# A change to a kernel

A Trainium2 kernel in raw Bass. Each change is traced through the code before it is run; then its result is given, and at the end why.

## The inputs

From the reference program:

~~~python
kernel_name = 'mk_gnn_preln_d4_gnn_r8_d1b5dc'
~~~

The reference program's inputs, by name, type and shape:

~~~text
x: float32 [384, 1024]
src: int32 [6144]
dst: int32 [6144]
edge_type_5: int32 [6144]
edge_type_8: int32 [6144]
edge_weight: float32 [6144]
L0_gnn_edge_type_weights: float32 [4]
L0_gnn_wq: float32 [1024, 1024]
L0_gnn_bq: float32 [1024]
L0_gnn_wk: float32 [1024, 1024]
L0_gnn_bk: float32 [1024]
L0_gnn_wv: float32 [1024, 1024]
L0_gnn_bv: float32 [1024]
L0_gnn_wiq: float32 [1024, 1024]
L0_gnn_biq: float32 [1024]
L0_gnn_wik: float32 [1024, 1024]
L0_gnn_bik: float32 [1024]
L0_gnn_wiv: float32 [1024, 1024]
L0_gnn_biv: float32 [1024]
L0_gnn_wo: float32 [1024, 1024]
L0_gnn_bo: float32 [1024]
L1_gnn_weight: float32 [8, 1024, 1024]
L1_gnn_root: float32 [1024, 1024]
L1_gnn_bias: float32 [1024]
L1_gnn_w_gate: float32 [2048, 1024]
L1_gnn_b_gate: float32 [1024]
L2_gnn_W_self0: float32 [1024, 1024]
L2_gnn_W_neigh0: float32 [1024, 1024]
L2_gnn_b0: float32 [1024]
L2_gnn_W_self1: float32 [1024, 1024]
L2_gnn_W_neigh1: float32 [1024, 1024]
L2_gnn_b1: float32 [1024]
L3_gnn_bias: float32 [1024]
~~~

## The kernel

This version passes the check below. Parts that the changes do not touch are left out, as marked.

~~~python
from contextlib import ExitStack
import concourse.bass as bass
from concourse import mybir
ALU = mybir.AluOpType
ACT = mybir.ActivationFunctionType
AX = mybir.AxisListType
F32 = mybir.dt.float32
F32R = mybir.dt.float32r
BF16 = mybir.dt.bfloat16
I32 = mybir.dt.int32
I16 = mybir.dt.int16
U16 = mybir.dt.uint16
P = 128
RING = 4
EPS = 1e-5
MASKED = -1e30
def need(eng, sem, value):
    if not (isinstance(value, int) and value <= 0):
        eng.wait_ge(sem, value)
# ... lines 20 to 26 left out
def build(nc, x, src, dst, et5, et8, ew, etw, wq, bq, wk, bk, wv, bv, wiq, biq, wik, bik, wiv, biv,
          wo, bo, rel_w, root, bias1, w_gate, b_gate, w_self0, w_neigh0, b0, w_self1, w_neigh1, b1,
          bias3, out):
    N, D = x.shape
    E = src.shape[0]
    R = rel_w.shape[0]
    H = 16
    DH = D // H
    NT = N // P
    KT = D // P
    EC = E // P
# ... lines 38 to 47 stand in the diff
        def sb(name, shape, dt, scope=ctx):
            return scope.enter_context(nc.sbuf_tensor(name, shape, dt))
        def sem(name):
            return ctx.enter_context(nc.semaphore(name))
        xres = sb("xres", [P, NT, D], F32)
        ident = sb("ident", [P, P], F32)
        ones_r = sb("ones_r", [P, P], F32R)
        counts16 = sb("counts16", [P, CELLS, N], U16)
# ... lines 56 to 61 stand in the diff
        stats = sb("stats", [P, NT, 2, 6], F32)
        mv = sb("mv", [P, NT, 2], F32)
# ... lines 64 to 67 left out
        raw = [sb(f"raw{i}", [P, D], F32) for i in range(RING)]
        whi = [sb(f"whi{i}", [P, KT, P], F32R) for i in range(RING)]
        wlo = [sb(f"wlo{i}", [P, KT, P], F32R) for i in range(RING)]
        whi_row = [w[:, :, :].rearrange("p k n -> p (k n)") for w in whi]
        wlo_row = [w[:, :, :].rearrange("p k n -> p (k n)") for w in wlo]
# ... lines 73 to 103 stand in the diff
        with ExitStack() as scope:
            sb("places_0_1", [P, 2, 2, KT, N], F32R, scope)
            pt = [sb(f"pt_{s}", [P, 2, NT, N], F32R, scope) for s in ("hi", "lo")]
# ... lines 107 to 117 left out
        with ExitStack() as scope:
            h = sb("h", [P, NT, D], F32, scope)
            h_row = [sb(f"h_row_{s}", [P, NT, D], F32R, scope) for s in ("hi", "lo")]
# ... lines 121 to 123 left out
            rel_r = sb("rel_r", [P, NT, N], F32R, scope)
            cnt = sb("cnt", [P, N], F32, scope)
# ... lines 126 to 139 stand in the diff
            v_turned v_hi v_lo
# ... lines 141 to 143 left out
            row_hi row_lo rel_ready agg_ready agg_read mean_hi mean_lo
# ... lines 145 to 147 left out
        S = {n: sem(n) for n in names}
# ... lines 149 to 164 left out
        M_CREDIT = 2
# ... lines 166 to 172 stand in the diff
        def hold(eng):
            eng.sem_inc(S["held_vec"] if eng is nc.vector else S["held_pool"], 1)
# ... lines 175 to 180 left out
        def _(sp_):
            sp_.dma_start(e_in[:, 0, :], src.rearrange("(c p) -> c p", p=P)).then_inc(S["edges_in"], 16)
            sp_.dma_start(e_in[:, 1, :], dst.rearrange("(c p) -> c p", p=P)).then_inc(S["edges_in"], 16)
            sp_.dma_start(e_in[:, 2, :], et5.rearrange("(c p) -> c p", p=P)).then_inc(S["edges_in"], 16)
            sp_.dma_start(e_in[:, 3, :], et8.rearrange("(c p) -> c p", p=P)).then_inc(S["edges_in"], 16)
# ... lines 186 to 241 left out
            for nt in range(NT):
                sp_.wait_ge(S["out_based"], nt + 1)
                sp_.dma_start(out.rearrange("(t p) d -> p t d", p=P)[:, nt, N:D],
                              u[:, nt, N:D]).then_inc(S["out_stored"], 16)
# ... lines 246 to 250 left out
        @block.tensor
# ... lines 252 to 297 stand in the diff
                    mm = pe.transpose(ps[:, 6 + y % 2, P * nt:P * nt + P],
                                      source[:, nt, P * f:P * f + P], ident[:, :])
                mm.then_inc(S["turned"], 1)
            def turn_weight(g, j):
                pe.wait_ge(raw_in[j % RING], use_of_slot(g, j))
                need(pe, S["w_lo"], g * KT + (j - 1))
                for k in range(KT):
                    mm = pe.transpose(ps[:, 2 + 2 * (j % 2) + k // 4, P * (k % 4):P * (k % 4) + P],
                                      raw[j % RING][:, P * k:P * k + P], ident[:, :])
                mm.then_inc(S["weight_turned"], 1)
            def column_tile(g, j, a):
                pe.wait_ge(S["w_lo"], g * KT + (j + 1))
                i = 0
                for k in range(KT):
                    for stationary, moving in ((whi, 0), (whi, 1), (wlo, 0)):
                        mm = pe.matmul(ps[:, j % 2, 0:N], stationary[j % RING][:, k, :],
                                       acts[:, a, moving, k, :], start=i == 0, stop=i == 3 * KT - 1)
# ... lines 315 to 327 stand in the diff
                    pe.wait_ge(S["out_lo"], g * KT + (j - 1 + O_CREDIT))
# ... lines 329 to 334 stand in the diff
            pe.wait_ge(S["out_lo"], O_CREDIT + 6 * KT)
            pe.wait_ge(S["w_lo"], T_WO + 2)
            for m in range(NT):
                for s in range(2):
                    need(pe, (S["v_hi"], S["v_lo"])[s], m)
                    for f in range(KT):
                        mm = pe.transpose(ps[:, 2 + 2 * s + f // 4, P * (f % 4):P * (f % 4) + P],
                                          acts[:, 2, s, f, P * m:P * m + P].bitcast(F32), ident[:, :])
                    mm.then_inc(S["v_turned"], 1)
            pe.wait_ge(S["v_hi"], NT)
            pe.wait_ge(S["v_lo"], NT)
            def scores(i, o):
                pe.wait_ge(q_staged[o % 2], i * 32 + 16 * (o // 2 + 1))
                for nt in range(NT):
                    need(pe, S["scores_read"], (i * 4 + (o - 1)) * NT + (nt + 1))
                    for n, (a, c) in enumerate(((0, 0), (0, 1), (1, 0))):
                        mm = pe.matmul(ps[:, nt, 0:N], q_st[:, a, o % 2, P * nt:P * nt + P],
# ... lines 352 to 391 left out
            def turn_y(j):
                pe.wait_ge(S["y_evacuated"], j + 1)
                need(pe, S["y_added"], j - 1)
                for nt in range(NT):
                    mm = pe.transpose(ps[:, 6 + j % 2, P * nt:P * nt + P],
                                      y_t[:, j % 2, P * nt:P * nt + P], ident[:, :])
                mm.then_inc(S["y_turned"], 1)
            for j in range(KT):
                if j + 2 < KT:
                    turn_weight(6, j + 2)
                need(pe, S["y_evacuated"], j - 1)
                column_tile(6, j, 0)
# ... lines 404 to 409 stand in the diff
                    if bank_free:
                        bank_free(nt)
                    for a, weight in ((0, whi_row), (0, wlo_row), (1, whi_row)):
                        for f in range(2):
                            mm = pe.matmul(ps[:, 2 * nt + f, :], stationary[a][:, k, P * nt:P * nt + P],
                                           weight[slot][:, HALF * f:HALF * f + HALF],
                                           start=first and a == 0 and weight is whi_row,
                                           stop=last and a == 1, skip_group_check=True)
                    if last and nt < NT - 1:
                        mm.then_inc(S["sum_ready"], 1)
                mm.then_inc(S["w_used"], 1)
            def start_relation(q, edges, a6):
                a6()
                for s in range(NT):
                    mm = pe.matmul(ps[:, 6, 0:N], ones_r[:, :], edges[:, s, :], start=s == 0, stop=s == NT - 1)
                mm.then_inc(S["agg_ready"], 1)
                sum_edges(q, edges, 0)
            def sum_edges(q, edges, k):
# ... lines 428 to 430 left out
                for s in range(NT):
                    for a in range(2):
                        mm = pe.matmul(ps[:, 7 - k % 2, 0:N], h_row[a][:, s, P * k:P * k + P],
# ... lines 434 to 497 left out
            for nt in range(NT):
                i = 0
                for k in range(NT):
                    for a, w in ((0, 0), (0, 1), (1, 0)):
                        mm = pe.matmul(ps[:, nt, 0:N], h_t[a][:, k, P * nt:P * nt + P], w3[w][:, k, :],
# ... lines 503 to 506 left out
        def _(act):
            link = Chain(act, S["act_chain"])
# ... lines 509 to 511 left out
            def key_rows(q):
                act.dma_start(key_i[:, 0, :], src[q * (E // 4):(q + 1) * (E // 4)].partition_broadcast(P))\
                   .then_inc(S["key_rows_in"], 16)
                act.dma_start(key_i[:, 1, :], dst[q * (E // 4):(q + 1) * (E // 4)].partition_broadcast(P))\
                   .then_inc(S["key_rows_in"], 16)
            key_rows(0)
            act.wait_ge(S["sp_max"], 1)
            act.activation(sp[:, 3, :], sp[:, 2, :], ACT.Exp, scale=-1.0).then_inc(S["sp_exp"], 1)
            act.wait_ge(S["sp_exp"], 1)
            act.activation(sp[:, 4, :], sp[:, 3, :], ACT.Ln, bias=1.0).then_inc(S["sp_ln"], 1)
            def layer_norm(n, target):
# ... lines 523 to 525 left out
                for nt in range(NT):
# ... lines 527 to 542 stand in the diff
                act.activation(target, ps[:, 6 + y % 2, 0:N], ACT.Copy).then_inc(S["turn_hi"], 1)
# ... lines 544 to 550 left out
            def row_high(t, slot, use):
                act.wait_ge(raw_in[slot], use)
                act.wait_ge(S["w_used"], t + 1)
                act.activation(whi_row[slot], raw[slot][:, :], ACT.Copy).then_inc(S["w_hi"], 1)
            def row_high_at(t):
# ... lines 556 to 561 stand in the diff
                for j in range(KT):
                    column_high(g, j + 2)
                    act.wait_ge(S["w_used"], g * KT + (j + 1 + W_CREDIT))
                    act.activation(acts[:, a, 0, j, :], ps[:, j % 2, 0:N], ACT.Identity,
                                   bias=bcol[:, bass.ds(g * KT + j, 1)]).then_inc(S["out_hi"], 1)
            with act.Fori(0, 3) as g:
                act.wait_ge(S["mask_made"], g // 2 + 1)
# ... lines 569 to 575 left out
            def exps(i, o):
                for nt in range(NT):
                    act.wait_ge(S["scores_read"], (i * 4 + o) * NT + (nt + 1))
                    act.activation(sc[:, o % 2, nt, :], sc[:, o % 2, nt, :], ACT.Exp, scale=-1.0,
                                   bias=nmax[:, o % 2, nt:nt + 1],
                                   accum_out=rsum[:, o % 2, nt:nt + 1]).then_inc(S["exp_ready"], 1)
# ... lines 582 to 618 left out
            def row_parts(n):
                for nt in range(NT):
# ... lines 621 to 623 left out
                    if n == 2:
                        act.wait_ge(S["agg_ready"], (KT + 1) * (R + 1))
                    act.activation(h_row[0][:, nt, :], h[:, nt, :], ACT.Copy).then_inc(S["row_hi"], 1)
            def mean_high(q, k):
# ... lines 628 to 633 stand in the diff
            def own_product(n, t0, q):
# ... lines 635 to 691 left out
            act.activation(w3[0][:, :, :], sparse_w[:, :, :], ACT.Copy).then_inc(S["w3_hi"], 1)
# ... lines 693 to 698 left out
        def _(dve):
            link = Chain(dve, S["vec_chain"])
            dve.sem_inc(S["w_used"], W_CREDIT)
# ... lines 702 to 712 stand in the diff
            dve.tensor_copy(ones_r[:, :], same[:, 0, :]).then_inc(S["ones_made"], 1)
            dve.wait_ge(S["edges_in"], 16 * 5)
            dve.tensor_copy(e_row[:, SRC, :], e_in[:, 0, :])
            dve.tensor_copy(e_row[:, DST, :], e_in[:, 1, :])
# ... lines 717 to 723 stand in the diff
            link(dve.tensor_scalar(sp[:, 1, :], etw_b[:, :], -1.0, None, ALU.mult))
            dve.tensor_tensor(sp[:, 2, :], etw_b[:, :], sp[:, 1, :], ALU.max).then_inc(S["sp_max"], 1)
            def norm_stats(nt):
                for f in range(2):
                    ins = dve.bn_stats(stats[:, nt, f, :], xres[:, nt, HALF * f:HALF * f + HALF])
                    link(ins)
                dve.bn_aggr(mv[:, nt, :], stats[:, nt, :, :].rearrange("p a b -> p (a b)")).then_inc(S["var_ready"], 1)
            def norm_shift(n, nt):
                dve.wait_ge(S["std_ready"], NT * n + nt + 1)
# ... lines 733 to 776 stand in the diff
                link(dve.tensor_copy(w_part[:, w, :], w_bf[:, w, :]))
# ... lines 778 to 815 stand in the diff
                dve.tensor_tensor(wlo[j % RING][:, :, :],
                                  ps[:, b:b + 2, :].rearrange("p b (k n) -> p (b k) n", n=P),
                                  whi[j % RING][:, :, :].bitcast(F32), ALU.subtract).then_inc(S["w_lo"], 1)
            def row_low(t, slot):
# ... lines 820 to 829 stand in the diff
                    dve.wait_ge(S["out_hi"], g * KT + (j + 1))
                    dve.scalar_tensor_tensor(acts[:, a, 1, j, :], ps[:, j % 2, 0:N], bcol[:, bass.ds(g * KT + j, 1)],
                                             acts[:, a, 0, j, :].bitcast(F32), ALU.add, ALU.subtract)\
# ... lines 833 to 838 stand in the diff
                dve.wait_ge(S["v_turned"], 2 * m + 2)
                dve.tensor_copy(v_rows[:, 1, m, :], ps[:, 4:6, :].rearrange("p b n -> p (b n)")).then_inc(S["v_lo"], 1)
            dve.wait_ge(S["mask_made"], 2)
            def score_max(i, o):
                for nt in range(NT):
# ... lines 844 to 846 left out
                    dve.tensor_tensor_reduce(sc[:, o % 2, nt, :], ps[:, nt, 0:N], mask[:, nt, :], -SCALE, 3e38,
                                             ALU.add, ALU.min, nmax[:, o % 2, nt:nt + 1]).then_inc(S["scores_read"], 1)
# ... lines 849 to 887 left out
            def add_y(j):
                dve.wait_ge(S["y_turned"], j + 1)
                dve.tensor_tensor(xres[:, :, P * j:P * j + P], xres[:, :, P * j:P * j + P],
                                  ps[:, 6 + j % 2, 0:N].rearrange("p (t n) -> p t n", t=NT), ALU.add)\
                   .then_inc(S["y_added"], 1)
            dve.wait_ge(S["x_in"], 32)
            for j in range(KT):
                if j + 2 < KT:
# ... lines 896 to 910 stand in the diff
                for nt in range(NT):
                    norm_shift(n, nt)
            def read_sums(q, k):
                dve.wait_ge(S["agg_ready"], q * (KT + 1) + (k + 2))
                need(dve, S["mean_lo"], q * KT + k)
                dve.tensor_tensor(mean_f[:, k % 2, :], ps[:, 7 - k % 2, 0:N], inv[:, :], ALU.mult)\
# ... lines 917 to 951 left out
            def add_bias(n, t_last, target, done):
                for nt in range(NT):
                    sum_of(n, t_last, nt)
                    for f in range(2):
                        half = slice(HALF * f, HALF * f + HALF)
                        ins = dve.tensor_tensor(target[:, nt, half], ps[:, 2 * nt + f, :], brow[:, half], ALU.add)
                        ins.then_inc(S[done], 1)
            dve.wait_ge(S["brow_in"], 16)
            add_bias(0, T_GX - 1, u, "u_ready")
# ... lines 961 to 966 stand in the diff
                sum_of(1, T_S0 - 1, nt)
                dve.wait_ge(S["gate_sum"], nt + 1)
                for f in range(2):
                    half = slice(HALF * f, HALF * f + HALF)
                    dve.tensor_tensor(h[:, nt, half], ps[:, 2 * nt + f, :], u[:, nt, half], ALU.mult)\
# ... lines 972 to 1003 left out
            for nt in range(NT):
                dve.wait_ge(S["out_psum"], nt + 1)
                dve.wait_ge(S["out_based"], nt + 1)
                dve.tensor_tensor(u[:, nt, 0:N], u[:, nt, 0:N], ps[:, nt, 0:N], ALU.add).then_inc(S["out_done"], 1)
        @block.gpsimd
        def _(pool):
            link = Chain(pool, S["pool_chain"])
            pool.memset(ident[:, :], 0.0).then_inc(S["ident_made"], 1)
# ... lines 1012 to 1018 stand in the diff
                               pattern=[[1, P]], channel_multiplier=-1).then_inc(S["later_made"], 1)
# ... lines 1020 to 1030 stand in the diff
                link(pool.tensor_tensor(flat, flat, term, ALU.add))
            link(pool.tensor_scalar(empty, empty, 0.0, MASKED, ALU.is_equal, ALU.mult))
            link(pool.affine_select(out=empty.rearrange("p (t n) -> p t n", t=NT),
                                    in_=empty.rearrange("p (t n) -> p t n", t=NT),
                                    compare_op=ALU.not_equal, fill=0.0, base=0,
                                    pattern=[[-P, NT], [1, N]], channel_multiplier=-1))
            link(pool.tensor_tensor(flat, flat, empty, ALU.add))
            pool.tensor_scalar(flat, flat, 1.0 / SCALE, None, ALU.mult).then_inc(S["mask_made"], 1)
            pool.wait_ge(S["v_lo"], NT)
            pool.wait_ge(S["v_hi"], NT)
            for o in range(2):
                for a in range(2):
                    r0 = DH * (1 - o)
                    pool.memset(q_st[r0:r0 + DH, a, o, :].bitcast(F32), 0.0).then_inc(S["q_cleared"], 1)
# ... lines 1045 to 1116 left out
~~~

## The check

Each version is built for the chip and then run in the instruction-level simulator with its race detector on. The run must end, and the outputs must be finite and agree with the reference within bounds. A version can fail by a data race, a semaphore race, a deadlock, NaN or inf, wrong values, a read of memory that it has not written, or a refusal by the build. The simulator fills memory that was never written with NaN and refuses most reads of bytes that still belong to an earlier tile.

## Change 1, to the kernel above

~~~diff
--- before.py
+++ after.py
@@ -38,10 +38,9 @@
     HALF = D // 2
     SCALE = float(DH) ** -0.5
     CELLS = R * NT
-    PASS = 8
-    NPASS = CELLS // PASS
+    DIGIT = 3
     EXP_STEP, EXP_BASE = 5, -120
-    assert N == NT * P and D == KT * P and E == EC * P and DH == 64 and CELLS % PASS == 0
+    assert N == NT * P and D == KT * P and E == EC * P and DH == 64 and DIGIT * R <= 24
     assert EXP_BASE + EXP_STEP * EC <= 127
     ctx = ExitStack()
     with ctx:
@@ -56,6 +55,10 @@
         total_r = sb("total_r", [P, NT, N], F32R)
         sparse_w = sb("sparse_w", [P, NT, N], F32)
         mask = sb("mask", [P, NT, N], F32)
+        iota = sb("iota", [P, N], I16)
+        e_col = sb("e_col", [P, 7, EC], F32)
+        digit_sum = sb("digit_sum", [P, R + 3], F32)
+        no_digits = sb("no_digits", [P, 1], I32)
         brow = sb("brow", [P, D], F32)
         bcol = sb("bcol", [P, 7 * KT], F32)
         b_in = sb("b_in", [7 * KT, P], F32)
@@ -73,31 +76,33 @@
         graph_base = nc.sbuf_base
         with ExitStack() as scope:
             hot_dst = sb("hot_dst", [P, EC, N], BF16, scope)
-            hot_rs = sb("hot_rs", [P, 4, PASS * P], BF16, scope)
+            hot_src = sb("hot_src", [P, 2, N], BF16, scope)
+            hot_rel = sb("hot_rel", [P, 2, N], BF16, scope)
+            hot_w = sb("hot_w", [P, 2, 3, N], BF16, scope)
             hot_val = sb("hot_val", [P, 2, N], BF16, scope)
-            hot_w = sb("hot_w", [P, 2, 3, N], BF16, scope)
             e_in = sb("e_in", [EC, 4, P], I32, scope)
             e_w = sb("e_w", [EC, P], F32, scope)
-            e_row = sb("e_row", [EC, 6, P], F32, scope)
-            e_col = sb("e_col", [P, 6, EC], F32, scope)
+            e_row = sb("e_row", [EC, 7, P], F32, scope)
             later = sb("later", [P, P], F32, scope)
-            same = sb("same", [P, 4, P], F32, scope)
+            same = sb("same", [P, 2, P], F32, scope)
             dup = sb("dup", [P, EC], F32, scope)
             live = sb("live", [P, EC], F32, scope)
             chunk_exp = sb("chunk_exp", [P, EC], I32, scope)
             chunk_val = sb("chunk_val", [P, EC], I32, scope)
             edge_val = sb("edge_val", [P, EC], F32, scope)
+            rel_exp = sb("rel_exp", [P, 2, EC], I32, scope)
             w_bf = sb("w_bf", [P, 3, EC], BF16, scope)
             w_part = sb("w_part", [P, 3, EC], F32, scope)
             w_rest = sb("w_rest", [P, 2, EC], F32, scope)
             etw_b = sb("etw_b", [P, 4], F32, scope)
             h0 = sb("h0", [P, NT, D], F32, scope)
+            packed = sb("packed", [P, NT * N], I32, scope)
+            digits = sb("digits", [P, 2, NT * N], I32, scope)
             spare = 3 * 2 * KT * N * 4 - (nc.sbuf_base - graph_base)
             if spare > 0:
                 sb("spare", [P, spare // 4 + 8], F32, scope)
-            iota = sb("iota", [P, R * N], I16, scope)
             key_i = sb("key_i", [P, 2, E // 4], I32, scope)
-            key_row = sb("key_row", [P, E // 4], F32, scope)
+            key_row = sb("key_row", [P, 2, E // 4], F32, scope)
             sp = sb("sp", [P, 6, 4], F32, scope)
         with ExitStack() as scope:
             acts = sb("acts", [P, 4, 2, KT, N], F32R, scope)
@@ -126,14 +131,19 @@
             inv = sb("inv", [P, N], F32, scope)
             u = sb("u", [P, NT, D], F32, scope)
             w3 = [sb(f"w3_{s}", [P, NT, N], F32R, scope) for s in ("hi", "lo")]
+        nc_scope = ExitStack()
+        with nc_scope as scope:
+            any_dst = sb("any_dst", [P, EC, N], BF16, scope)
+            any_rel = sb("any_rel", [P, 4, N], BF16, scope)
         u_t = [a[:, :, :].rearrange("p t d -> p (t d)").rearrange("p (k n) -> p k n", k=KT)
                for a in h_row]
         ps = ctx.enter_context(nc.psum_tensor("ps", [P, 8, 512], F32))
         names = """x_in edges_in key_rows_in etw_in bcol_in brow_in out_stored
             iota_made ident_made later_made exp_made ones_made
-            edge_rows edges_turned edge_cols keys_read hot_dst_made hot_rs_made hot_rs_used
-            counts_by_vec counts_by_act edge_vals_made hot_m_made hot_m_used mask_decoded
-            sparse_kept sp_max sp_exp sp_ln mask_made total_made
+            edge_rows edges_turned edge_cols keys_made hots_made hots_used packed_made digits_made
+            digits_kept check_ready check_summed check_made counts_final
+            any_dst_made any_rel_made any_rel_used any_counts_read any_key_moved
+            hot_val_made hot_val_used mask_decoded sparse_kept sp_max sp_exp sp_ln mask_made total_made
             var_ready std_ready shift_ready h_ready
             turned turn_hi turn_lo
             weight_turned w_hi w_lo w_used out_hi out_lo
@@ -166,7 +176,7 @@
         Y_H0, Y_H1 = 0, KT
         Y_U, Y_H2 = 2 * KT, 3 * KT
         Y_MID, Y_H3 = 4 * KT, 5 * KT
-        SRC, DST, KEY, KEY2, TYPE, WEIGHT = range(6)
+        SRC, DST, KEY, REL_KEY, TYPE, REL, WEIGHT = range(7)
         QUARTER = EC // 4
         def use_of_slot(g, j):
             return (g * (KT // RING) + (j // RING + 1)) * 16
@@ -252,46 +262,28 @@
         def _(pe):
             pe.wait_ge(S["ident_made"], 2)
             pe.wait_ge(S["edge_rows"], 1)
-            for f in range(6):
+            for f in range(7):
                 mm = pe.transpose(ps[:, 0, EC * f:EC * f + EC], e_row[:, f, :], ident[0:EC, 0:EC])
             mm.then_inc(S["edges_turned"], 1)
             pe.wait_ge(S["bcol_in"], 16 * 7)
             pe.transpose(ps[:, 1, 0:7 * KT], b_in[:, :], ident[0:7 * KT, 0:7 * KT]).then_inc(S["edges_turned"], 1)
             pe.wait_ge(S["edge_cols"], 2)
-            pe.wait_ge(S["hot_dst_made"], EC)
-            def count_chunks(n0, c0, first, last):
-                for j in range(4):
-                    n, c = n0 + j, c0 + j
-                    pe.wait_ge(S["hot_rs_made"], n + 1)
-                    for b in range(PASS):
-                        mm = pe.matmul(ps[:, b, 0:N], hot_rs[:, j, P * b:P * b + P], hot_dst[:, c, :],
-                                       start=first and j == 0, stop=last and j == 3)
-                    mm.then_inc(S["hot_rs_used"], 1)
-            with pe.Fori(0, NPASS) as p:
-                pe.wait_ge(S["counts_by_vec"], p * (PASS // 2) + 1)
-                pe.wait_ge(S["counts_by_act"], p * (PASS // 2) + 1)
-                count_chunks(p * EC, 0, True, False)
-                with pe.Fori(1, EC // 4 - 1) as c4:
-                    count_chunks(p * EC + c4 * 4, c4 * 4, False, False)
-                count_chunks(p * EC + (EC - 4), EC - 4, False, True)
-            pe.wait_ge(S["counts_by_vec"], NPASS * (PASS // 2) + 1)
-            pe.wait_ge(S["counts_by_act"], NPASS * (PASS // 2) + 1)
-            def mask_chunks(c0, first, last):
+            def count_chunks(c0, first, last):
                 for j in range(2):
                     c = c0 + j
-                    pe.wait_ge(S["hot_m_made"], c + 1)
+                    pe.wait_ge(S["hots_made"], c + 1)
                     for s in range(NT):
-                        pe.matmul(ps[:, s, 0:N], hot_val[:, j, P * s:P * s + P], hot_dst[:, c, :],
+                        pe.matmul(ps[:, s, 0:N], hot_src[:, j, P * s:P * s + P], hot_rel[:, j, :],
                                   start=first and j == 0, stop=last and j == 1)
                         for w in range(3):
                             mm = pe.matmul(ps[:, NT + s, 0:N], hot_dst[:, c, P * s:P * s + P],
                                            hot_w[:, j, w, :], start=first and j == 0 and w == 0,
                                            stop=last and j == 1 and w == 2)
-                    mm.then_inc(S["hot_m_used"], 1)
-            mask_chunks(0, True, False)
+                    mm.then_inc(S["hots_used"], 1)
+            count_chunks(0, True, False)
             with pe.Fori(1, EC // 2 - 1) as c2:
-                mask_chunks(c2 * 2, False, False)
-            mask_chunks(EC - 2, False, True)
+                count_chunks(c2 * 2, False, False)
+            count_chunks(EC - 2, False, True)
             def turn(y, source, f):
                 need(pe, S["turn_lo"], y - 1)
                 for nt in range(NT):
@@ -315,13 +307,26 @@
                         i += 1
                 mm.then_inc(S["w_used"], 1)
             pe.wait_ge(S["h_ready"], NT)
-            pe.wait_ge(S["mask_decoded"], 1)
-            pe.wait_ge(S["sparse_kept"], 1)
             for f in range(KT):
                 turn(Y_H0 + f, h0, f)
+            def mask_chunks(c0, first, last):
+                for j in range(2):
+                    c = c0 + j
+                    pe.wait_ge(S["hot_val_made"], c + 1)
+                    for s in range(NT):
+                        mm = pe.matmul(ps[:, 5 + s, 0:N], hot_val[:, j, P * s:P * s + P], hot_dst[:, c, :],
+                                       start=first and j == 0, stop=last and j == 1)
+                    mm.then_inc(S["hot_val_used"], 1)
+            pe.wait_ge(S["sparse_kept"], 1)
+            pe.wait_ge(S["turn_lo"], Y_H0 + KT)
+            mask_chunks(0, True, False)
+            with pe.Fori(1, EC // 2 - 1) as c2:
+                mask_chunks(c2 * 2, False, False)
+            mask_chunks(EC - 2, False, True)
+            pe.wait_ge(S["packed_made"], 1)
             turn_weight(0, 0)
+            pe.wait_ge(S["mask_decoded"], 1)
             turn_weight(0, 1)
-            pe.wait_ge(S["turn_lo"], Y_H0 + KT)
             def eight_tiles(g, a):
                 for j in range(KT):
                     turn_weight(g, j + 2)
@@ -329,6 +334,9 @@
                     column_tile(g, j, a)
             with pe.Fori(0, 3) as g:
                 eight_tiles(g, 0)
+            pe.wait_ge(S["check_ready"], 1)
+            pe.matmul(ps[:, 7, 0:1], ones_r[:, :].bitcast(F32), digit_sum[:, R + 2:R + 3], start=True, stop=True)\
+              .then_inc(S["check_summed"], 1)
             pe.wait_ge(S["out_lo"], O_CREDIT + 3 * KT)
             with pe.Fori(3, 6) as g:
                 eight_tiles(g, g - 2)
@@ -404,6 +412,23 @@
                 if j:
                     turn_y(j - 1)
             turn_y(KT - 1)
+            def any_chunks(r, c0, first, last):
+                for j in range(4):
+                    c = c0 + j
+                    pe.wait_ge(S["any_rel_made"], r * EC + (c + 1))
+                    for s in range(NT):
+                        mm = pe.matmul(ps[:, s, 0:N], any_rel[:, j, P * s:P * s + P], any_dst[:, c, :],
+                                       start=first and j == 0, stop=last and j == 3)
+                    mm.then_inc(S["any_rel_used"], 1)
+            pe.wait_ge(S["check_made"], 1)
+            with pe.If(pe.value_load(no_digits[0:1, 0:1], min_val=0, max_val=1) > 0):
+                pe.wait_ge(S["any_dst_made"], EC)
+                with pe.Fori(0, R) as r:
+                    pe.wait_ge(S["any_counts_read"], r + 1)
+                    any_chunks(r, 0, True, False)
+                    with pe.Fori(1, EC // 4 - 1) as c4:
+                        any_chunks(r, c4 * 4, False, False)
+                    any_chunks(r, EC - 4, False, True)
             def row_block(t, slot, stationary, k, first=False, last=False, bank_free=None):
                 pe.wait_ge(S["w_lo"], t + 1)
                 for nt in range(NT):
@@ -527,16 +552,11 @@
                     act.wait_ge(S["shift_ready"], NT * n + nt + 1)
                     act.activation(target[:, nt, :], xres[:, nt, :], ACT.Relu, bias=shift[:, nt, :],
                                    scale=rstd[:, nt, :]).then_inc(S["h_ready"], 1)
+            for q in range(1, 4):
+                act.wait_ge(S["keys_made"], q)
+                key_rows(q)
             layer_norm(0, h0)
-            for q in range(1, 4):
-                act.wait_ge(S["keys_read"], q)
-                key_rows(q)
-            with act.Fori(0, NPASS) as p:
-                act.wait_ge(S["hot_rs_used"], p * EC + (EC + RING))
-                for b in range(PASS // 2, PASS):
-                    act.activation(counts16[:, p * PASS + b, :], ps[:, b, 0:N], ACT.Copy)\
-                       .then_inc(S["counts_by_act"], 1)
-            act.wait_ge(S["hot_m_used"], EC + M_CREDIT)
+            act.wait_ge(S["hots_used"], EC + M_CREDIT)
             act.activation(sparse_w[:, :, :], ps[:, NT:2 * NT, 0:N], ACT.Copy).then_inc(S["sparse_kept"], 1)
             def turned_high(y, target):
                 act.wait_ge(S["turned"], y + 1)
@@ -556,6 +576,10 @@
                 row_high(t, t % RING, 16 * (t // RING + 1))
             for f in range(KT):
                 turned_high(Y_H0 + f, acts[:, 0, 0, f, :])
+            for r in range(R):
+                act.wait_ge(S["digits_made"], r + 1)
+                act.activation(counts16[:, NT * r:NT * r + NT, :].rearrange("p t n -> p (t n)"), digits[:, r % 2, :],
+                               ACT.Copy, accum_out=digit_sum[:, r:r + 1]).then_inc(S["digits_kept"], 1)
             column_high(0, 0)
             column_high(0, 1)
             def eight_tiles(g, a):
@@ -628,6 +652,7 @@
                 act.wait_ge(S["agg_read"], q * (KT + 1) + (k + 2))
                 act.activation(mean[0][:, k % 2, :], mean_f[:, k % 2, :], ACT.Copy).then_inc(S["mean_hi"], 1)
             def relation_edges(r):
+                act.wait_ge(S["counts_final"], 1)
                 need(act, S["agg_ready"], r * (KT + 1))
                 act.activation(rel_r[:, :, :], counts16[:, bass.ds(r * NT, NT), :], ACT.Copy)\
                    .then_inc(S["rel_ready"], 1)
@@ -702,11 +727,11 @@
             dve.sem_inc(S["out_lo"], O_CREDIT)
             dve.sem_inc(S["head_lo"], O_CREDIT)
             dve.sem_inc(S["pv_done"], PV_CREDIT)
-            for name in ("counts_by_vec", "counts_by_act", "mask_made", "mean_lo"):
+            for name in ("mask_made", "mean_lo", "any_counts_read"):
                 dve.sem_inc(S[name], 1)
-            dve.sem_inc(S["hot_rs_used"], RING)
-            dve.sem_inc(S["dup_found"], 4)
-            dve.sem_inc(S["hot_m_used"], M_CREDIT)
+            for name in ("dup_found", "hots_used", "hot_val_used"):
+                dve.sem_inc(S[name], M_CREDIT)
+            dve.sem_inc(S["any_rel_used"], 4)
             dve.memset(epsc[:, :], EPS).then_inc(S["ones_made"], 1)
             dve.memset(same[:, 0, :], 1.0).then_inc(S["ones_made"], 1)
             dve.wait_ge(S["ones_made"], 2)
@@ -717,7 +742,8 @@
             dve.tensor_copy(e_row[:, TYPE, :], e_in[:, 2, :])
             dve.tensor_copy(e_row[:, WEIGHT, :], e_w[:, :])
             dve.scalar_tensor_tensor(e_row[:, KEY, :], e_in[:, 0, :], float(N), e_in[:, 1, :], ALU.mult, ALU.add)
-            dve.scalar_tensor_tensor(e_row[:, KEY2, :], e_in[:, 3, :], float(N), e_in[:, 0, :], ALU.mult, ALU.add)\
+            dve.tensor_copy(e_row[:, REL, :], e_in[:, 3, :])
+            dve.scalar_tensor_tensor(e_row[:, REL_KEY, :], e_in[:, 3, :], float(N), e_in[:, 0, :], ALU.mult, ALU.add)\
                .then_inc(S["edge_rows"], 1)
             dve.wait_ge(S["etw_in"], 16)
             link(dve.tensor_scalar(sp[:, 0, :], etw_b[:, :], 0.0, None, ALU.max))
@@ -733,44 +759,14 @@
                 link(dve.reciprocal(rstd[:, nt, :], std[:, nt, :]))
                 dve.scalar_tensor_tensor(shift[:, nt, :], mv[:, nt, 0:1], -1.0, rstd[:, nt, :], ALU.mult, ALU.mult)\
                    .then_inc(S["shift_ready"], 1)
-            dve.wait_ge(S["x_in"], 16)
-            for nt in range(NT):
-                norm_stats(nt)
             dve.wait_ge(S["edges_turned"], 2)
-            dve.tensor_copy(e_col[:, :, :], ps[:, 0, 0:6 * EC].rearrange("p (f c) -> p f c", f=6))\
+            dve.tensor_copy(e_col[:, :, :], ps[:, 0, 0:7 * EC].rearrange("p (f c) -> p f c", f=7))\
                .then_inc(S["edge_cols"], 1)
             dve.tensor_copy(bcol[:, :], ps[:, 1, 0:7 * KT]).then_inc(S["edge_cols"], 1)
             dve.wait_ge(S["edge_cols"], 2)
-            dve.wait_ge(S["iota_made"], 1)
-            with dve.Fori(0, EC // 4) as c4:
-                for j in range(4):
-                    dve.tensor_scalar(hot_dst[:, c4 * 4 + j, :], iota[:, 0:N], e_col[:, DST, bass.ds(c4 * 4 + j, 1)],
-                                      None, ALU.is_equal).then_inc(S["hot_dst_made"], 1)
-            for nt in range(NT):
-                norm_shift(0, nt)
-            dve.wait_ge(S["later_made"], 2)
-            with dve.Fori(0, 4) as q:
-                dve.wait_ge(S["key_rows_in"], q * 32 + 32)
-                dve.scalar_tensor_tensor(key_row[:, :], key_i[:, 0, :], float(N), key_i[:, 1, :], ALU.mult, ALU.add)\
-                   .then_inc(S["keys_read"], 1)
-                dve.wait_ge(S["keys_read"], q + 1)
-                hold(dve)
-                with dve.Fori(0, QUARTER // 4) as c4:
-                    for j in range(4):
-                        dve.wait_ge(S["dup_found"], q * QUARTER + (c4 * 4 + (j + 1)))
-                        dve.scalar_tensor_tensor(same[:, j, :], key_row[:, bass.ds((c4 * 4 + j) * P, P)],
-                                                 e_col[:, KEY, bass.ds(q * QUARTER + (c4 * 4 + j), 1)],
-                                                 later[:, :], ALU.is_equal, ALU.mult,
-                                                 accum_out=dup[:, bass.ds(q * QUARTER + (c4 * 4 + j), 1)])\
-                           .then_inc(S["dup_found"], 1)
-                dve.wait_ge(S["dup_found"], q * QUARTER + (QUARTER + 4))
-            dve.wait_ge(S["exp_made"], 1)
-            dve.wait_ge(S["dup_found"], EC + 4)
-            link(dve.tensor_scalar(live[:, :], dup[:, :], 0.0, None, ALU.is_equal))
-            link(dve.tensor_scalar(chunk_val[:, :], chunk_exp[:, :], 23, None, ALU.logical_shift_left))
-            link(dve.tensor_scalar(edge_val[:, :], e_col[:, TYPE, :], 0.125, 1.0, ALU.mult, ALU.add))
-            link(dve.tensor_tensor(edge_val[:, :], edge_val[:, :], live[:, :], ALU.mult))
-            link(dve.tensor_tensor(edge_val[:, :], edge_val[:, :], chunk_val[:, :].bitcast(F32), ALU.mult))
+            link(dve.tensor_scalar(rel_exp[:, 0, :], e_col[:, REL, :], float(DIGIT), 127.0, ALU.mult, ALU.add))
+            link(dve.tensor_scalar(rel_exp[:, 1, :], rel_exp[:, 0, :], 23, None, ALU.logical_shift_left))
+            rel_place = rel_exp[:, 1, :].bitcast(F32)
             left = e_col[:, WEIGHT, :]
             for w in range(3):
                 link(dve.tensor_copy(w_bf[:, w, :], left))
@@ -778,38 +774,84 @@
                 if w < 2:
                     link(dve.tensor_tensor(w_rest[:, w, :], left, w_part[:, w, :], ALU.subtract))
                     left = w_rest[:, w, :]
-            with dve.Fori(0, NPASS) as p:
-                with dve.Fori(0, EC // 4) as c4:
-                    for j in range(4):
-                        dve.wait_ge(S["hot_rs_used"], p * EC + (c4 * 4 + (j + 1)))
-                        dve.tensor_scalar(hot_rs[:, j, :], iota[:, bass.ds(p * (PASS * P), PASS * P)],
-                                          e_col[:, KEY2, bass.ds(c4 * 4 + j, 1)], None, ALU.is_equal)\
-                           .then_inc(S["hot_rs_made"], 1)
-                dve.wait_ge(S["hot_rs_used"], p * EC + (EC + RING))
-                for b in range(PASS // 2):
-                    dve.tensor_copy(counts16[:, p * PASS + b, :], ps[:, b, 0:N]).then_inc(S["counts_by_vec"], 1)
-            with dve.Fori(0, EC // 2) as c2:
+            dve.wait_ge(S["iota_made"], 1)
+            dve.wait_ge(S["later_made"], 2)
+            def one_hots(c0):
                 for j in range(2):
-                    dve.wait_ge(S["hot_m_used"], c2 * 2 + (j + 1))
-                    col = bass.ds(c2 * 2 + j, 1)
+                    c = c0 + j
+                    col = bass.ds(c, 1)
+                    dve.wait_ge(S["hots_used"], c + (j * 0 + 1))
+                    dve.tensor_scalar(hot_dst[:, c, :], iota[:, :], e_col[:, DST, col], None, ALU.is_equal)
+                    dve.tensor_scalar(hot_rel[:, j, :], iota[:, :], e_col[:, DST, col], rel_place[:, col],
+                                      ALU.is_equal, ALU.mult)
+                    dve.tensor_scalar(hot_src[:, j, :], iota[:, :], e_col[:, SRC, col], None, ALU.is_equal)
                     for w in range(3):
-                        dve.tensor_scalar(hot_w[:, j, w, :], iota[:, 0:N], e_col[:, SRC, col],
-                                          w_part[:, w, col], ALU.is_equal, ALU.mult)
-                    dve.tensor_scalar(hot_val[:, j, :], iota[:, 0:N], e_col[:, SRC, col], edge_val[:, col],
-                                      ALU.is_equal, ALU.mult).then_inc(S["hot_m_made"], 1)
-            dve.wait_ge(S["hot_m_used"], EC + M_CREDIT)
-            packed = key_i[:, 1, 0:NT * N]
-            types = key_i[:, 0, 0:NT * N]
-            dve.tensor_copy(packed.bitcast(F32).rearrange("p (t n) -> p t n", t=NT), ps[:, 0:NT, 0:N])\
-               .then_inc(S["mask_decoded"], 1)
-            dve.wait_ge(S["mask_decoded"], 1)
-            link(dve.tensor_scalar(types, packed, 20, 7, ALU.logical_shift_right, ALU.bitwise_and))
-            dve.tensor_copy(key_row[:, 0:NT * N], types).then_inc(S["mask_decoded"], 1)
-            dve.wait_ge(S["sp_ln"], 1)
-            dve.tensor_tensor(sp[:, 5, :], sp[:, 0, :], sp[:, 4, :], ALU.add).then_inc(S["sp_made"], 1)
+                        ins = dve.tensor_scalar(hot_w[:, j, w, :], iota[:, :], e_col[:, SRC, col],
+                                                w_part[:, w, col], ALU.is_equal, ALU.mult)
+                    ins.then_inc(S["hots_made"], 1)
+            def find_later(q, c2):
+                for j in range(2):
+                    c = c2 * 2 + (q * QUARTER + j)
+                    dve.wait_ge(S["dup_found"], c + 1)
+                    dve.scalar_tensor_tensor(same[:, j, :], key_row[:, q % 2, bass.ds((c2 * 2 + j) * P, P)],
+                                             e_col[:, KEY, bass.ds(c, 1)], later[:, :], ALU.is_equal, ALU.mult,
+                                             accum_out=dup[:, bass.ds(c, 1)]).then_inc(S["dup_found"], 1)
+            for q in range(4):
+                dve.wait_ge(S["key_rows_in"], q * 32 + 32)
+                need(dve, S["dup_found"], (q - 1) * QUARTER + M_CREDIT if q > 1 else 0)
+                dve.scalar_tensor_tensor(key_row[:, q % 2, :], key_i[:, 0, :], float(N), key_i[:, 1, :],
+                                         ALU.mult, ALU.add).then_inc(S["keys_made"], 1)
+                dve.wait_ge(S["keys_made"], q + 1)
+                hold(dve)
+                with dve.Fori(0, QUARTER // 2) as c2:
+                    one_hots(c2 * 2 + q * QUARTER)
+                    find_later(q, c2)
+                if q < NT:
+                    dve.wait_ge(S["x_in"], 16)
+                    norm_stats(q)
+            for nt in range(NT):
+                norm_shift(0, nt)
+            dve.wait_ge(S["exp_made"], 1)
+            dve.wait_ge(S["dup_found"], EC + M_CREDIT)
+            link(dve.tensor_scalar(live[:, :], dup[:, :], 0.0, None, ALU.is_equal))
+            link(dve.tensor_scalar(chunk_val[:, :], chunk_exp[:, :], 23, None, ALU.logical_shift_left))
+            link(dve.tensor_scalar(edge_val[:, :], e_col[:, TYPE, :], 0.125, 1.0, ALU.mult, ALU.add))
+            link(dve.tensor_tensor(edge_val[:, :], edge_val[:, :], live[:, :], ALU.mult))
+            link(dve.tensor_tensor(edge_val[:, :], edge_val[:, :], chunk_val[:, :].bitcast(F32), ALU.mult))
             def turned_low(y, target, hi):
                 dve.wait_ge(S["turn_hi"], y + 1)
                 dve.tensor_tensor(target, ps[:, 6 + y % 2, 0:N], hi.bitcast(F32), ALU.subtract).then_inc(S["turn_lo"], 1)
+            dve.wait_ge(S["hots_used"], EC + M_CREDIT)
+            dve.tensor_scalar(packed[:, :].rearrange("p (t n) -> p t n", t=NT), ps[:, 0:NT, 0:N], 2.0 ** 30, None,
+                              ALU.min).then_inc(S["packed_made"], 1)
+            for f in range(KT):
+                turned_low(Y_H0 + f, acts[:, 0, 1, f, :], acts[:, 0, 0, f, :])
+            dve.wait_ge(S["packed_made"], 1)
+            for r in range(R):
+                need(dve, S["digits_kept"], r - 1)
+                if r < R - 1:
+                    ins = dve.tensor_scalar(digits[:, r % 2, :], packed[:, :], DIGIT * r, 2 ** DIGIT - 1,
+                                            ALU.logical_shift_right, ALU.bitwise_and)
+                else:
+                    ins = dve.tensor_scalar(digits[:, r % 2, :], packed[:, :], DIGIT * r, None,
+                                            ALU.logical_shift_right)
+                ins.then_inc(S["digits_made"], 1)
+                with dve.Fori(r * EC // R // 2, (r + 1) * EC // R // 2) as c2:
+                    for j in range(2):
+                        dve.wait_ge(S["hot_val_used"], c2 * 2 + (j + 1))
+                        col = bass.ds(c2 * 2 + j, 1)
+                        dve.tensor_scalar(hot_val[:, j, :], iota[:, :], e_col[:, SRC, col], edge_val[:, col],
+                                          ALU.is_equal, ALU.mult).then_inc(S["hot_val_made"], 1)
+            dve.wait_ge(S["hot_val_used"], EC + M_CREDIT)
+            codes = key_i[:, 1, 0:NT * N]
+            types = key_i[:, 0, 0:NT * N]
+            dve.tensor_copy(codes.bitcast(F32).rearrange("p (t n) -> p t n", t=NT), ps[:, 5:5 + NT, 0:N])\
+               .then_inc(S["mask_decoded"], 1)
+            dve.wait_ge(S["mask_decoded"], 1)
+            link(dve.tensor_scalar(types, codes, 20, 7, ALU.logical_shift_right, ALU.bitwise_and))
+            dve.tensor_copy(key_row[:, 0, 0:NT * N], types).then_inc(S["mask_decoded"], 1)
+            dve.wait_ge(S["sp_ln"], 1)
+            dve.tensor_tensor(sp[:, 5, :], sp[:, 0, :], sp[:, 4, :], ALU.add).then_inc(S["sp_made"], 1)
             def column_low(g, j):
                 dve.wait_ge(S["w_hi"], g * KT + (j + 1))
                 b = 2 + 2 * (j % 2)
@@ -820,10 +862,15 @@
                 dve.wait_ge(S["w_hi"], t + 1)
                 dve.tensor_tensor(wlo_row[slot], raw[slot][:, :], whi_row[slot].bitcast(F32), ALU.subtract)\
                    .then_inc(S["w_lo"], 1)
-            for f in range(KT):
-                turned_low(Y_H0 + f, acts[:, 0, 1, f, :], acts[:, 0, 0, f, :])
             column_low(0, 0)
             column_low(0, 1)
+            dve.wait_ge(S["digits_kept"], R)
+            link(dve.tensor_reduce(digit_sum[:, R:R + 1], digit_sum[:, 0:R], AX.X, ALU.add))
+            link(dve.tensor_reduce(digit_sum[:, R + 1:R + 2], digits[:, (R - 1) % 2, :], AX.X, ALU.max))
+            link(dve.tensor_scalar(digit_sum[:, R + 1:R + 2], digit_sum[:, R + 1:R + 2], float(2 ** DIGIT),
+                                   float(2 * E), ALU.is_ge, ALU.mult))
+            dve.tensor_tensor(digit_sum[:, R + 2:R + 3], digit_sum[:, R:R + 1], digit_sum[:, R + 1:R + 2], ALU.add)\
+               .then_inc(S["check_ready"], 1)
             def eight_tiles(g, a):
                 for j in range(KT):
                     column_low(g, j + 2)
@@ -833,6 +880,8 @@
                        .then_inc(S["out_lo"], 1)
             with dve.Fori(0, 3) as g:
                 eight_tiles(g, g + 1)
+            dve.wait_ge(S["check_summed"], 1)
+            dve.tensor_scalar(no_digits[:, :], ps[:, 7, 0:1], float(E), None, ALU.not_equal).then_inc(S["check_made"], 1)
             with dve.Fori(3, 6) as g:
                 eight_tiles(g, g - 3)
             for m in range(NT):
@@ -896,15 +945,30 @@
                     column_low(6, j + 2)
                 else:
                     row_low(T_WO + j + 2, (j + 2) % RING)
-                if 1 <= j <= NT:
-                    link(dve.tensor_reduce(mask[:, j - 1, :],
-                                           counts16[:, :, :].rearrange("p (r t) n -> p t n r", t=NT)[:, j - 1],
-                                           AX.X, ALU.add))
-                    dve.tensor_copy(total_r[:, j - 1, :], mask[:, j - 1, :]).then_inc(S["total_made"], 1)
                 if j:
                     add_y(j - 1)
             add_y(KT - 1)
             dve.wait_ge(S["y_added"], KT)
+            dve.wait_ge(S["check_made"], 1)
+            with dve.If(dve.value_load(no_digits[0:1, 0:1], min_val=0, max_val=1) > 0):
+                with dve.Fori(0, EC) as c:
+                    dve.tensor_scalar(any_dst[:, c, :], iota[:, :], e_col[:, DST, bass.ds(c, 1)],
+                                      None, ALU.is_equal).then_inc(S["any_dst_made"], 1)
+                with dve.Fori(0, R) as r:
+                    with dve.Fori(0, EC // 4) as c4:
+                        for j in range(4):
+                            dve.wait_ge(S["any_rel_used"], r * EC + (c4 * 4 + (j + 1)))
+                            dve.tensor_scalar(any_rel[:, j, :], iota[:, :], e_col[:, REL_KEY, bass.ds(c4 * 4 + j, 1)],
+                                              None, ALU.is_equal).then_inc(S["any_rel_made"], 1)
+                    dve.wait_ge(S["any_rel_used"], r * EC + (EC + 4))
+                    dve.tensor_copy(counts16[:, bass.ds(r * NT, NT), :], ps[:, 0:NT, 0:N])\
+                       .then_inc(S["any_counts_read"], 1)
+                    dve.tensor_scalar(e_col[:, REL_KEY, :], e_col[:, REL_KEY, :], -float(N), None, ALU.add)\
+                       .then_inc(S["any_key_moved"], 1)
+                    dve.wait_ge(S["any_key_moved"], r + 1)
+                    hold(dve)
+                dve.wait_ge(S["any_counts_read"], R + 1)
+            dve.sem_inc(S["counts_final"], 1)
             def layer_norm(n):
                 for nt in range(NT):
                     norm_stats(nt)
@@ -961,6 +1025,10 @@
             for k in range(KT):
                 row_low(T_GX + k + 2, (k + 2) % RING)
                 turned_low(Y_U + k, u_t[1][:, k, :], u_t[0][:, k, :])
+                if k < NT:
+                    link(dve.tensor_reduce(mask[:, k, :], counts16[:, :, :].rearrange(
+                        "p (r t) n -> p t n r", t=NT)[:, k], AX.X, ALU.add))
+                    dve.tensor_copy(total_r[:, k, :], mask[:, k, :]).then_inc(S["total_made"], 1)
             for k in range(KT):
                 row_low(T_GU + k + 2, (k + 2) % RING)
             for nt in range(NT):
@@ -1012,7 +1080,7 @@
             pool.wait_ge(S["ident_made"], 1)
             pool.affine_select(out=ident[:, :], in_=ident[:, :], compare_op=ALU.not_equal, fill=1.0, base=0,
                                pattern=[[-1, P]], channel_multiplier=1).then_inc(S["ident_made"], 1)
-            pool.iota(iota[:, :], pattern=[[1, R * N]], base=0, channel_multiplier=0).then_inc(S["iota_made"], 1)
+            pool.iota(iota[:, :], pattern=[[1, N]], base=0, channel_multiplier=0).then_inc(S["iota_made"], 1)
             pool.memset(later[:, :], 1.0).then_inc(S["later_made"], 1)
             pool.wait_ge(S["later_made"], 1)
             pool.affine_select(out=later[:, :], in_=later[:, :], compare_op=ALU.is_gt, fill=0.0, base=0,
@@ -1020,11 +1088,11 @@
             pool.iota(chunk_exp[:, :], pattern=[[EXP_STEP, EC]], base=EXP_BASE + 127, channel_multiplier=0)\
                 .then_inc(S["exp_made"], 1)
             pool.wait_ge(S["mask_decoded"], 2)
-            types = key_row[:, 0:NT * N]
+            types = key_row[:, 0, 0:NT * N]
             empty = key_i[:, 1, 0:NT * N].bitcast(F32)
             flat = mask[:, :, :].rearrange("p t n -> p (t n)")
             pool.wait_ge(S["sp_made"], 1)
-            term = iota[:, 0:2 * NT * N].bitcast(F32)
+            term = key_row[:, 1, 0:NT * N]
             link(pool.tensor_scalar(flat, types, 0.0, sp[:, 5, 3:4], ALU.is_equal, ALU.mult))
             for t in range(1, 5):
                 link(pool.tensor_scalar(term, types, float(t), sp[:, 5, t - 1:t], ALU.is_equal, ALU.mult))
~~~

### Trace

1. Hunks in order.
   - Constants: PASS becomes DIGIT = 3.
   - Persistent `iota`, `e_col`, `digit_sum` and `no_digits` are added.
   - Graph scope: `hot_rs` goes; `hot_src`, `hot_rel`, `rel_exp`, `packed` and `digits` come; `key_row` gains a second slot.
   - A scope holds `any_dst` and `any_rel`. Semaphores are renamed and a REL field is added.
   - PE: seven edge transposes; one `count_chunks` on banks 0-3; h0 turns on banks 6-7 moved ahead of `mask_chunks` on banks 5-6; a check matmul in bank 7; a fallback under `If`.
   - ACT: keys before the norm, digits into `counts16`, and a `counts_final` wait.
   - DVE: credits, one-hots, duplicate search, packed counts, digits interleaved with `hot_val`, check, fallback, and a moved total.
   - Pool: a smaller iota, and `term` in `key_row`.

2. Sizes. `DH == 64` and H = 16 give D = 1024 and KT = 8. `ps[:, 0:NT, 0:N]`, the digit count and banks `2*nt+f` fit NT = 2, N = 256, and the file name points to R = 8. DIGIT * R = 24 meets the assertion. EC is not printed; `EXP_BASE + EXP_STEP * EC <= 127` bounds it at 49, and 32 is a plausible value.

3. Can a one-hot slot be rewritten too early? `hots_used` starts at M_CREDIT = 2.
   - Chunks 0 and 1 wait for 1 and 2, and pass on credits.
   - Chunk 2 waits for 3, after chunk 0 was consumed.
   - Chunk 17 waits for 18, so chunk 15 was consumed. Chunk 31 waits for 32, so chunk 29 was.
   - PE waits `hots_made >= c + 1`, and the increment sits on the last of six writes in DVE's strict FIFO.

   The slots hold.

4. Are the packed counts exact? `rel_place` is 2^(3*rel), at most 2^21 and exact in bf16. Digits below 8 sum to less than 2^24. A lower digit overflow reduces the digit sum, and a top digit of 8 or more adds 2E. `link` surrounds the exponent and shift steps. The arithmetic closes.

5. Keys and duplicates. For q = 0 and 1 no slot wait is needed. q = 2 waits `dup_found` = QUARTER + 2, which means quarter 0 is finished; q = 3 likewise covers quarter 1. ACT waits `keys_made` 1, 2, 3 before reloading `key_i`. It enters `layer_norm` only afterwards, while DVE issues `norm_stats` without waiting for ACT's norm. No cycle forms.

6. Banks around the turn. `packed` is read from banks 0-1 and `sparse_w` from banks 2-3. The h0 turns use 6 and 7. PE then waits `turn_lo >= Y_H0 + KT`, that is 8, before `mask_chunks` writes 5 and 6. `turn_weight(0, 0)` on banks 2-3 follows `sparse_kept`, and `turn_weight(0, 1)` on banks 4-5 follows `mask_decoded`. PSUM is ordered.

7. Progress through the new middle. ACT waits `hots_used` = EC + 2, then performs the eight `turned_high`. DVE performs `packed` and the eight `turned_low`, then digits and `hot_val`. PE passes `turn_lo` 8 and consumes chunks. For `digits`, r = 2 waits for one kept digit, which ACT supplies independently of PE. No deadlock shows.

8. What do the h0 turns write, and is it still needed? ACT has `turned_high(Y_H0 + f, acts[:, 0, 0, f, :])`; DVE has `turned_low(Y_H0 + f, acts[:, 0, 1, f, :], ...)`. The removed PE lines `pe.wait_ge(S["mask_decoded"], 1)` and `pe.wait_ge(S["sparse_kept"], 1)` used to hold every turn until the mask product was finished. Now the turns precede `mask_chunks`.

9. Addresses. `graph_base = nc.sbuf_base` is followed by a scope whose first tensor is `hot_dst` [P, EC, N] BF16: 512 bytes per chunk from offset 0. That scope closes, and the next opens with `acts` [P, 4, 2, KT, N] F32R, again from offset 0. Place 0 high is 8 * 256 * 4 = 8192 bytes, [0, 8192). Place 0 low is [8192, 16384). `spare` uses 3*2*KT*N*4 = 49152 to push only `key_i`, `key_row` and `sp` beyond three places, which confirms the overlay. It does not protect `hot_dst`.

10. Test by chunks. With f = 0, ACT writes bytes [0, 1024), which are `hot_dst` chunks 0 and 1. f = 4 replaces chunks 8 and 9. DVE's low f = 0 replaces chunks 16 and 17, and low f = 7 replaces [15360, 16384), chunks 30 and 31. At EC = 32 nothing of `hot_dst` survives; for any EC, chunk 0 is lost.

11. Does the mask product read that tensor? Yes: `pe.matmul(ps[:, 5 + s, 0:N], hot_val[...], hot_dst[:, c, :], ...)`. Is `hot_dst` written again? Its only writer in the printed code is `one_hots`, ended before `packed_made`. The second phase rewrites only `hot_val`. `any_dst` is another name, and is written much later, inside `If`.

12. Could this instead be a race? ACT's and DVE's writes follow `hots_used` = EC + 2, so the count reads are finished. The mask read follows `turn_lo` = 8, and each `turned_low` waits for its `turn_hi`. All writes therefore precede the read. The order is certain, and so is the wrong content: fp32 activations are taken as bf16 one-hots.

13. If such a read were allowed, the decoded bits `20, 7` would be arbitrary types, and pairs without an edge would rarely stay zero. The mask formed by Pool would be finite but wrong. Infinity in PSUM is conceivable from large misread halves times the chunk scale.

14. Remaining places. The check matmul in bank 7 is read before `check_made`, and PE reaches the heads only after `out_lo` for six groups. `relation_edges` waits `counts_final`. `term` in `key_row[:, 1]` is free after `mask_decoded` 2. The removed `hot_rs` (8 KiB) exceeds the added `packed` and `digits` (6 KiB), and `spare` absorbs the difference.

15. Weighing. The only fault found is met on every schedule: `mask_chunks` reads, under the name `hot_dst`, bytes last written as `acts`. With a simulator that refuses reads of another tile's bytes, the expected first report is that refusal; wrong values are the runner-up. The forecast is a failure at the first mask matmul.

Verdict before the run: it reads memory that it has not written, or goes out of bounds (chance of passing: 6 in 100).

### Result

The version read memory that it had not written, or went out of bounds.

~~~text
RuntimeError: Attempt to read data for sbuf tensor hot_dst (id: 38) accessed memory that's potentially conflicting with
  - acts (line 48, 
~~~

## Trying a fix

Steps 8 to 12 found it: the refused read of hot_dst (id 38) is mask_chunks', and the h0 turns had overwritten it as acts (line 48); the message is cut there. Place 0 must cover only tensors dead before those turns. Reordering the graph scope keeps the early turns.

~~~diff
--- before.py
+++ after.py
@@ -76,9 +76,7 @@
         graph_base = nc.sbuf_base
         with ExitStack() as scope:
-            hot_dst = sb("hot_dst", [P, EC, N], BF16, scope)
             hot_src = sb("hot_src", [P, 2, N], BF16, scope)
             hot_rel = sb("hot_rel", [P, 2, N], BF16, scope)
             hot_w = sb("hot_w", [P, 2, 3, N], BF16, scope)
-            hot_val = sb("hot_val", [P, 2, N], BF16, scope)
             e_in = sb("e_in", [EC, 4, P], I32, scope)
             e_w = sb("e_w", [EC, P], F32, scope)
@@ -86,4 +84,14 @@
             later = sb("later", [P, P], F32, scope)
             same = sb("same", [P, 2, P], F32, scope)
+            rel_exp = sb("rel_exp", [P, 2, EC], I32, scope)
+            w_bf = sb("w_bf", [P, 3, EC], BF16, scope)
+            w_part = sb("w_part", [P, 3, EC], F32, scope)
+            w_rest = sb("w_rest", [P, 2, EC], F32, scope)
+            etw_b = sb("etw_b", [P, 4], F32, scope)
+            place_0_left = 2 * KT * N * 4 - (nc.sbuf_base - graph_base)
+            if place_0_left > 0:
+                sb("place_0_rest", [P, place_0_left // 4 + 8], F32, scope)
+            hot_dst = sb("hot_dst", [P, EC, N], BF16, scope)
+            hot_val = sb("hot_val", [P, 2, N], BF16, scope)
             dup = sb("dup", [P, EC], F32, scope)
             live = sb("live", [P, EC], F32, scope)
@@ -91,9 +99,4 @@
             chunk_val = sb("chunk_val", [P, EC], I32, scope)
             edge_val = sb("edge_val", [P, EC], F32, scope)
-            rel_exp = sb("rel_exp", [P, 2, EC], I32, scope)
-            w_bf = sb("w_bf", [P, 3, EC], BF16, scope)
-            w_part = sb("w_part", [P, 3, EC], F32, scope)
-            w_rest = sb("w_rest", [P, 2, EC], F32, scope)
-            etw_b = sb("etw_b", [P, 4], F32, scope)
             h0 = sb("h0", [P, NT, D], F32, scope)
             packed = sb("packed", [P, NT * N], I32, scope)
~~~

hot_dst, hot_val, h0 and the edge values now start past place 0. The tensors left beneath it are last used before hots_used reaches EC + 2 or before norm_shift, and ACT's turns follow both. At EC = 32 the scope holds about 48.8 KB before spare, under 49152, so the tail keeps its place. The likely remaining risk is a second fault in the fallback or digit check that the first one hid. Chance of passing: 72 in 100.

The patched version was refused by the build.

~~~text
AssertionError: ran out of SBUF while allocating tensor key_row (dt.float32[128, 2, 1536]); need 12288B, have 8352B (base=220992, top=229344)
  line 1185, in kernel: build(nc, *args)
  line 108, in build: key_row = sb("key_row", [P, 2, E // 4], F32, scope)
  line 48, in sb: return scope.enter_context(nc.sbuf_tensor(name, shape, dt))
~~~

### A second try, on top of the first

The first cause still stands untested; its patch fell short on space. key_row's [128, 2, 1536] gives E = 6144 and EC = 48. The build needs 12288 B for key_row and 96 B for sp from base 220992: 233376, which is 4032 past top 229344. The padding of place 0 set that off. The totals fit NT = 3 and N = 384, so a place is 24576 B, the tensors beneath it fill 17024, and the padding costs 7616 against 3584 free. A repair must save 4032 B. packed takes NT * N * 4 = 4608. The persistent mask has the same size and is idle: the last digit read of packed precedes mask_decoded on DVE, and Pool writes mask only after mask_decoded reaches 2. So packed can be an I32 view of mask.

~~~diff
--- before.py
+++ after.py
@@ -100,5 +100,5 @@
             edge_val = sb("edge_val", [P, EC], F32, scope)
             h0 = sb("h0", [P, NT, D], F32, scope)
-            packed = sb("packed", [P, NT * N], I32, scope)
+            packed = mask[:, :, :].rearrange("p t n -> p (t n)").bitcast(I32)
             digits = sb("digits", [P, 2, NT * N], I32, scope)
             spare = 3 * 2 * KT * N * 4 - (nc.sbuf_base - graph_base)
~~~

The end falls from 233376 to 228768, leaving 576 B below 229344. hot_dst stays beyond place 0, key_i still starts beyond three places, and packed is ordered before Pool's first mask write by mask_decoded. New risks are an unprinted early use of mask and key_row and sp lying about 3 KB higher, over tensors of a later scope. A second fault in the fallback or check may also show, since no patched version has run yet. Chance of passing: 77 in 100.

The patched version passed the check.

The pass confirms the layout cause, the view of `mask` and the fit in space; the patched version was not run on a chip. The patch cures the fault and keeps the early turns; it gives up padding below `hot_dst`. Correct the first try's "At EC = 32 the scope holds about 48.8 KB before spare, under 49152, so the tail keeps its place": EC is 48 and three places are 73728 bytes. With the first patch 90112 bytes precede `key_i`, with the second 85504, against 82496 in the version that built, so `spare` is not allocated and the tail moved. That nothing unprinted uses `mask` early was a guess at left-out lines. The pass does not show that the fallback was entered.

## Why change 1 failed

The deciding rule, from the message and the task's check, is that the simulator refuses most reads, under the old name, of bytes claimed by another tensor, this matmul's among them. The starting kernel had the same overlay, but the turns waited for `mask_decoded` and `sparse_kept`, so its mask product was finished first.

The second run adds a rule of space: moving a tensor past an overlay pays for every byte of padding, and a tensor can borrow another's bytes only where their uses are ordered apart.

The code's semaphores order the overwrite before the read. A chip would therefore multiply by activation bytes and build a wrong mask (not run).

The trace in hindsight. The forecast of the failure was right, and steps 8 to 11 decided it. The build's E = 6144 gives EC = 48, against step 2's plausible 32, and the space totals fit NT = 3 and N = 384. Place 0 is then 24576 bytes and a chunk is 768. f = 4 still covers chunks 8 and 9, and low f = 0 covers 16 and 17, but chunks 32 to 47 lie beyond place 0; chunk 0 is lost either way. In step 14, `packed` and `digits` add 13824 bytes, more than the 8192 of `hot_rs`, and `spare` absorbs nothing: three places are 73728 bytes, not step 9's 49152, and 82496 bytes already precede it, so it is not allocated. Step 6's banks widen likewise: `packed` is read from banks 0 to 2, `sparse_w` from 3 to 5, and the mask product uses 5 to 7. Step 13's decoded values were not run. The first result settles step 15's choice between a refused read and wrong values. The pass supports the outputs that rest on steps 4 and 14, without showing whether the fallback ran.

To carry over. When work that writes an overlaid tensor is moved ahead of another product, list every remaining read of the tensors under it and check their byte ranges; semaphores that order the two only make the overwrite certain. Before moving a tensor, derive the sizes and total the space.
